# A change to a kernel

A Trainium2 kernel in Tile for eight cores. Each change is traced through the code before it is run; then its result is given, and at the end why.

## The inputs

From the reference program:

~~~python
kernel_name = 'mk_conv_seq_d1_conv_nhwc64_3f3014'
_drawn_inputs = setup_float32
def setup_float32(seed: int = 0):
    np.random.seed(seed)
    _w = jnp.asarray
    def _rec_inputs():
        import jax
        import jax.numpy as jnp
        _gk = jax.random.key(0)
        x = -8.161e-05 + 0.9999 * jax.random.normal(jax.random.fold_in(_gk, 1), (8, 512, 207, 64), jnp.float32)
        return x
    x = _rec_inputs()
    def _L0_conv_setup():
        import jax, jax.numpy as jnp
        import numpy as np
        from jax import lax
        _DEC_LO = np.array([-0.010597401784997278, 0.032883011666982945, 0.030841381835986965, -0.18703481171888114, -0.02798376941698385, 0.6308807679295904, 0.7148465705525415, 0.23037781330885523], dtype=np.float32)
        _DEC_HI = np.array([-0.23037781330885523, 0.7148465705525415, -0.6308807679295904, -0.02798376941698385, 0.18703481171888114, 0.030841381835986965, -0.032883011666982945, -0.010597401784997278], dtype=np.float32)
        _L = 8
        _LEVEL = 3
        _ANA_K = jnp.asarray(np.stack([_DEC_LO[::-1].copy(), _DEC_HI[::-1].copy()]))[:, None, :]
        _SYN_K = jnp.asarray(np.stack([_DEC_LO, _DEC_HI]))[None, :, :]
        def _dwt(sig):
            out = lax.conv_general_dilated(sig[:, None, :], _ANA_K, (2,), [(_L - 2, _L - 1)], dimension_numbers=('NCH', 'OIH', 'NCH'))
            return (out[:, 0], out[:, 1])
        def _idwt(ca, cd):
            lhs = jnp.stack([ca, cd], axis=1)
            out = lax.conv_general_dilated(lhs, _SYN_K, (1,), [(1, 1)], lhs_dilation=(2,), dimension_numbers=('NCH', 'OIH', 'NCH'))
            return out[:, 0]
        key = jax.random.key(0)
        ks = jax.random.split(key, 4)
        B, T, N, D = (8, 512, 207, 64)
        x = jax.random.normal(ks[0], (B, T, N, D), dtype=jnp.float32)
        component_weights = jax.random.normal(ks[1], (_LEVEL + 1, 1, 1, D, 1), dtype=jnp.float32) * 0.2
        proj_w = jax.random.normal(ks[2], (D, D), dtype=jnp.float32) * (1.0 / np.sqrt(D).astype(np.float32))
        proj_b = jax.random.normal(ks[3], (D,), dtype=jnp.float32) * 0.01
        return {'x': x, 'component_weights': component_weights, 'proj_w': proj_w, 'proj_b': proj_b}
    _L0_conv_all = _L0_conv_setup()
    _L0_conv_in = {k: v for k, v in _L0_conv_all.items() if k in ('component_weights', 'proj_w', 'proj_b', )}
    del _L0_conv_all
    return {
        "x": x,
        "L0_conv_component_weights": _L0_conv_in["component_weights"],
        "L0_conv_proj_w": _L0_conv_in["proj_w"],
        "L0_conv_proj_b": _L0_conv_in["proj_b"],
    }
def setup_float32(seed=0):
    import zlib
    import numpy as np
    out = dict(_drawn_inputs(seed))
    spreads = {}
    factors = {'L0_conv_proj_b': 4.73}
    for name, (base, spread) in spreads.items():
        noise = np.random.default_rng([zlib.crc32(name.encode()), seed]).standard_normal(out[name].shape)
        drawn = base * np.exp(spread * noise) if base else spread * noise
        out[name] = jnp.asarray(drawn.astype(out[name].dtype))
    for name, factor in factors.items():
        out[name] = (out[name] * factor).astype(out[name].dtype)
    return out
def setup_inputs():
    return {k: jnp.asarray(v).astype(jnp.bfloat16) for k, v in setup_float32(0).items()}
~~~

## The kernel

This version passes the check below.

~~~python
import numpy as np
import ml_dtypes
from concourse import mybir
import concourse.bass as bass
from concourse.libnrt import (
    PhysicalAddress,
    get_dma_mask_from_physical,
    logical_to_physical_core_id,
)
T, N, D, B = 512, 207, 64, 8
NC = 107
KT = 5
WIDTHS = (14, 14, 27, 52)
PAIRS = [(0, 0), (1, 0), (1, 1), (2, 1), (2, 2), (3, 2), (3, 3), (4, 3)]
BIAS_PAIRS = {(0, 0), (2, 1), (2, 2), (4, 3)}
G = 8
CW = G * D
N0 = 32
NB0 = 25
NS = 4
WORKERS = 7
def input_shard_spec():
    return {}
def _analysis(filt, n):
    m = (n + 13 - 8) // 2 + 1
    a = np.zeros((m, n))
    k = filt[::-1]
    for i in range(m):
        for j in range(8):
            t = 2 * i - 6 + j
            if 0 <= t < n:
                a[i, t] = k[j]
    return a
def _matrices():
    lo = np.array([-0.010597401784997278, 0.032883011666982945, 0.030841381835986965, -0.18703481171888114,
                   -0.02798376941698385, 0.6308807679295904, 0.7148465705525415, 0.23037781330885523], np.float32).astype(np.float64)
    hi = np.array([-0.23037781330885523, 0.7148465705525415, -0.6308807679295904, -0.02798376941698385,
                   0.18703481171888114, 0.030841381835986965, -0.032883011666982945, -0.010597401784997278], np.float32).astype(np.float64)
    l1, h1 = _analysis(lo, T), _analysis(hi, T)
    l2, h2 = _analysis(lo, l1.shape[0]), _analysis(hi, l1.shape[0])
    l3, h3 = _analysis(lo, l2.shape[0]), _analysis(hi, l2.shape[0])
    bands = [l3 @ l2 @ l1, h3 @ l2 @ l1, h2 @ l1, h1]
    a = np.zeros((KT, NC, T))
    off = 0
    for band, w in zip(bands, WIDTHS):
        for k, rows in enumerate(np.array_split(np.arange(band.shape[0]), KT)):
            a[k, off:off + len(rows)] = band[rows]
        off += w
    for k in range(KT):
        for j in range(4):
            assert (k, j) in PAIRS or not a[k, :, j * 128:(j + 1) * 128].any()
    ana = np.zeros((128, len(PAIRS), NC), np.float32)
    syn = np.zeros((NC + 1, len(PAIRS), 128), np.float32)
    for p, (k, j) in enumerate(PAIRS):
        blk = a[k, :, j * 128:(j + 1) * 128]
        ana[:, p, :] = blk.T
        syn[:NC, p, :] = blk
        if (k, j) in BIAS_PAIRS:
            syn[NC, p, :] = 1.0
    return ana.astype(ml_dtypes.bfloat16), syn.astype(ml_dtypes.bfloat16)
def _onehot():
    e = np.zeros((128, KT * NC), np.float32)
    for k in range(KT):
        off = k * NC
        for i, w in enumerate(WIDTHS):
            e[i, off:off + w] = 1.0
            off += w
    return e
def _spans(total, first):
    out, at = [], 0
    while at < total:
        g = first.pop(0) if first else G
        start = min(at, total - g)
        out.append((start, g, at - start))
        at = start + g
    return out
def _worker_chunks():
    return [(True, *c) for c in _spans(NB0, [4, 6])] + [(False, *c) for c in _spans(N, [])]
def _units(chunks):
    return [(0, (0, 1)), (0, (2, 3))] + [(c, (0, 1, 2, 3)) for c in range(1, len(chunks))]
def kernel(tc, ins, outs):
    nc = tc.nc
    bf, f32 = mybir.dt.bfloat16, mybir.dt.float32
    x, out = ins["x"], outs[0]
    cw, pw, pb = (ins["L0_conv_" + k][:] for k in ("component_weights", "proj_w", "proj_b"))
    with tc.high_priority():
        pid = nc.partition_id()
    ana_np, syn_np = _matrices()
    b16 = ml_dtypes.bfloat16
    ana_d = nc.inline_tensor(ana_np, name="ana_c")
    syn_d = nc.inline_tensor(syn_np, name="syn_c")
    misc_d = nc.inline_tensor(np.concatenate([np.eye(128), _onehot()], 1).astype(b16), name="misc_c")
    chunks = _worker_chunks()
    units = _units(chunks)
    R = len(units)
    with (
        tc.sbuf_pool(name="const", bufs=1) as const,
        tc.sbuf_pool(name="slots", bufs=1) as slotp,
        tc.sbuf_pool(name="xin", bufs=6) as xp,
        tc.sbuf_pool(name="ct", bufs=2) as ctp,
        tc.sbuf_pool(name="yout", bufs=4) as yp,
        tc.psum_pool(name="ps1", bufs=2) as ps1p,
        tc.psum_pool(name="ps1b", bufs=1) as ps1bp,
        tc.psum_pool(name="ps2", bufs=2) as ps2p,
        tc.psum_pool(name="ps2b", bufs=1) as ps2bp,
        tc.psum_pool(name="ps3", bufs=2) as ps3p,
    ):
        ana = const.tile([128, len(PAIRS), NC], bf, name="ana")
        syn = const.tile([NC + 1, len(PAIRS), 128], bf, name="syn")
        misc = const.tile([128, 128 + KT * NC], bf, name="misc")
        eye, onehot = misc[:, :128], misc[0:4, 128:]
        pws = const.tile([64, 2, 64], bf, name="pws")
        cws = const.tile([4, 2, 64], bf, name="cws")
        zz = const.tile([128, 128], bf, name="zz")
        zz2 = const.tile([128, 8], bf, name="zz2")
        pblk = const.tile([128, 128], bf, name="pblk")
        scale = const.tile([128, KT, NC], f32, name="scale")
        cps = const.tile([NC + 1, 2, KT, CW], bf, name="cps")
        slots = [[slotp.tile([128, 4 * CW], bf, name=f"slot{w}_{s}") for s in range(NS)] for w in range(WORKERS)]
        nc.vector.memset(zz[:], 0.0)
        nc.scalar.dma_start(out=cws[:], in_=cw.rearrange("l a b d c -> (l a b) (d c)").unsqueeze(1).to_broadcast([4, 2, 64]))
        nc.scalar.dma_start(out=misc[:], in_=misc_d[:])
        nc.scalar.dma_start(out=ana[:], in_=ana_d[:])
        nc.scalar.dma_start(out=pws[:], in_=pw.unsqueeze(1).to_broadcast([64, 2, 64]))
        nc.scalar.dma_start(out=syn[:], in_=syn_d[:])
        nc.gpsimd.dma_start(
            out=cps[NC:NC + 1, :, :, :].rearrange("p b k (g d) -> p (b k g) d", g=G),
            in_=pb.rearrange("(o d) -> o d", o=1).unsqueeze(1).to_broadcast([1, 2 * KT * G, D]),
        )
        def prologue():
            nc.scalar.copy(zz2[:], zz[:, :8])
            nc.vector.memset(pblk[:], 0.0)
            warm = ps3p.tile([128, 128], f32, name="ps3")
            for i in range(34):
                nc.tensor.matmul(warm[:], lhsT=zz[:], rhs=zz[:], start=True, stop=True)
            sa = ps1p.tile([128, 4 * NC], f32, name="a1")
            sb = ps1bp.tile([128, NC], f32, name="b1")
            cw2 = cws[:].rearrange("p a d -> p (a d)")
            nc.tensor.matmul(sa[:], lhsT=cw2, rhs=onehot[:, :4 * NC], start=True, stop=True)
            nc.tensor.matmul(sb[:], lhsT=cw2, rhs=onehot[:, 4 * NC:], start=True, stop=True)
            nc.vector.tensor_copy(scale[:, 0:4, :], sa[:].rearrange("p (k c) -> p k c", k=4))
            nc.vector.tensor_copy(scale[:, 4, :], sb[:])
            pst = ps2p.tile([128, 64], f32, name="a2")
            nc.tensor.matmul(pst[:], lhsT=pws[:].rearrange("p a d -> p (a d)"), rhs=eye[0:64, 0:64], start=True, stop=True)
            nc.vector.tensor_copy(pblk[0:64, 0:64], pst[0:64, :])
            nc.vector.tensor_copy(pblk[64:128, 64:128], pst[64:128, :])
        count = [0]
        def compute(xt, yflat, n):
            cp = cps[:, count[0] % 2]
            count[0] += 1
            gs = n // 2
            cols = n * D
            y = yflat.rearrange("p (j c) -> p j c", j=4)
            ct = ctp.tile([128, 4, KT, NC], bf, name="ct")
            b1 = ps1bp.tile([128, 4, NC], f32, name="b1")
            b2 = ps2bp.tile([NC, 4, 128], f32, name="b2")
            for g in range(gs):
                a1 = ps1p.tile([128, 4, NC], f32, name="a1")
                for p, (k, j) in enumerate(PAIRS):
                    first = p == 0 or PAIRS[p - 1][0] != k
                    last = p == len(PAIRS) - 1 or PAIRS[p + 1][0] != k
                    dst = a1[:, k, :] if k < 4 else b1[:, g, :]
                    nc.tensor.matmul(dst, lhsT=xt[:, j, g * 128:(g + 1) * 128], rhs=ana[:, p, :], start=first, stop=last)
                nc.vector.tensor_tensor(out=ct[:, g, 0:4, :], in0=a1[:], in1=scale[:, 0:4, :], op=mybir.AluOpType.mult)
                nc.vector.tensor_tensor(out=ct[:, g, 4, :], in0=b1[:, g, :], in1=scale[:, 4, :], op=mybir.AluOpType.mult)
                a2 = ps2p.tile([NC, 4, 128], f32, name="a2")
                for k in range(KT):
                    dst = a2[:, k, :] if k < 4 else b2[:, g, :]
                    nc.tensor.matmul(dst, lhsT=ct[:, g, k, :], rhs=pblk[:], start=True, stop=True)
                nc.scalar.copy(cp[0:NC, 0:4, g * 128:(g + 1) * 128], a2[:])
            nc.scalar.copy(cp[0:NC, 4, :cols].rearrange("p (g c) -> p g c", g=gs), b2[:, :gs, :])
            for j in range(4):
                a3 = ps3p.tile([128, CW], f32, name="ps3")
                nc.tensor.matmul(a3[:, :cols], lhsT=eye, rhs=xt[:, j, :cols], start=True, stop=False)
                mine = [p for p in range(len(PAIRS)) if PAIRS[p][1] == j]
                for p in mine:
                    nc.tensor.matmul(a3[:, :cols], lhsT=syn[:, p, :], rhs=cp[:, PAIRS[p][0], :cols], start=False, stop=p == mine[-1])
                if j % 2:
                    nc.scalar.copy(y[:, j, :], a3[:, :cols])
                else:
                    nc.vector.tensor_copy(y[:, j, :], a3[:, :cols])
        def store(eng, b, n0, n, src, c0, js=(0, 1, 2, 3)):
            eng.dma_start(
                out=out[b, js[0] * 128:(js[-1] + 1) * 128, n0 + c0:n0 + n, :].rearrange("(j p) n d -> p j (n d)", p=128),
                in_=src.rearrange("p (j c) -> p j c", j=len(js))[:, :, c0 * D:n * D],
            )
        nsem = WORKERS * NS + NS
        with tc.collective(
            replica_groups=[list(range(8))],
            shared_outs=[s[:] for ws in slots for s in ws],
            sems=nsem,
        ) as cc:
            recv = [[cc.sems[w * NS + s] for s in range(NS)] for w in range(WORKERS)]
            credit = cc.sems[WORKERS * NS:]
            def rank_of(arm):
                return arm.logical % 8
            def phys_of(arm, rank):
                return logical_to_physical_core_id(arm.logical - arm.logical % 8 + rank, arm.node_id_4)
            engines_of = {w: (16 if w < 4 else 8) for w in range(1, 8)}
            def load(src, n):
                xt = xp.tile([128, 4, CW], bf, name="xt")
                nc.sync.dma_start(out=xt[:, :, :n * D], in_=src.rearrange("(j p) n d -> p j (n d)", p=128))
                return xt
            with tc.If(pid == 0) as cmp:
                own = _spans(N0, [4, 6])
                xts = [load(x[0, :, n0:n0 + n, :], n) for n0, n, c0 in own]
                prologue()
                for xt, (n0, n, c0) in zip(xts, own):
                    y = yp.tile([128, 4 * CW], bf, name="y")
                    compute(xt, y[:, :4 * n * D], n)
                    store(nc.scalar, 0, n0, n, y[:, :4 * n * D], c0)
                for i, (c, js) in enumerate(units):
                    b0, n0, n, c0 = chunks[c]
                    s = i % NS
                    for w in range(WORKERS):
                        cc.wait_inc(recv[w][s], engines_of[w + 1], acquire=[slots[w][s][:]])
                        store(nc.sync, 0 if b0 else w + 1, (N0 + w * NB0 if b0 else 0) + n0, n, slots[w][s][:, :len(js) * n * D], c0, js)
                    if i + NS < R:
                        for arm in tc.SwitchCoreId([mybir.EngineType.Pool]):
                            if rank_of(arm) == 0:
                                for w in range(WORKERS):
                                    pa = PhysicalAddress.from_phys(phys_of(arm, w + 1), node_id=arm.node_id_4)
                                    mask = get_dma_mask_from_physical(arm.pa.phys, phys_of(arm, w + 1))
                                    cc.remote_sem_update(credit[s], pid=pa.pnc, routing_id=pa.rid,
                                                         dma_engine_mask=1 << (mask.bit_length() - 1), release=[slots[w][s][:]])
            with cmp.Else():
                def load_chunk(c):
                    b0, n0, n, _ = chunks[c]
                    if b0:
                        return load(x[0, :, bass.ds(pid * NB0 + (N0 - NB0 + n0), n), :], n)
                    return load(x[bass.ds(pid, 1), :, n0:n0 + n, :].rearrange("o t n d -> (o t) n d"), n)
                ahead = 4
                xts = [load_chunk(c) for c in range(ahead)]
                prologue()
                i = 0
                for c, (b0, n0, n, c0) in enumerate(chunks):
                    if c + ahead < len(chunks):
                        xts.append(load_chunk(c + ahead))
                    y = yp.tile([128, 4 * CW], bf, name="y")
                    compute(xts[c], y[:, :4 * n * D], n)
                    while i < R and units[i][0] == c:
                        js = units[i][1]
                        s = i % NS
                        if i >= NS:
                            cc.wait_inc(credit[s], 1, block_collective=True)
                        for arm in tc.SwitchCoreId([mybir.EngineType.Pool]):
                            r = rank_of(arm)
                            if r:
                                dst = phys_of(arm, 0)
                                pa = PhysicalAddress.from_phys(dst, node_id=arm.node_id_4)
                                cc.remote_dma(slots[r - 1][s][:, :len(js) * n * D], y[:, js[0] * n * D:(js[-1] + 1) * n * D],
                                              remote_sem=recv[r - 1][s], pid=pa.pnc, routing_id=pa.rid,
                                              dma_engine_mask=get_dma_mask_from_physical(arm.pa.phys, dst))
                        i += 1
~~~

## The check

Each version is built for the chip and then run in the instruction-level simulator with its race detector on. The run must end, and the outputs must be finite and agree with the reference within bounds. A version can fail by a data race, a semaphore race, a deadlock, NaN or inf, wrong values, a read of memory that it has not written, or a refusal by the build. The simulator fills memory that was never written with NaN and refuses most reads of bytes that still belong to an earlier tile. Tile gives a tile its slot at its first write; tiles of one tag take their slots in the order in which the code first writes them, while other ready work may be reordered; a deadlock over slots is found when the kernel is built.

## Change 1, to the kernel above

~~~diff
--- before.py
+++ after.py
@@ -16,7 +16,7 @@
 G = 8
 CW = G * D
 N0 = 32
-NB0 = 25
+NB0 = 26
 NS = 4
 WORKERS = 7
 def input_shard_spec():
@@ -76,6 +76,8 @@
     return out
 def _worker_chunks():
     return [(True, *c) for c in _spans(NB0, [4, 6])] + [(False, *c) for c in _spans(N, [])]
+def _start(core):
+    return core * 207 // 8
 def _units(chunks):
     return [(0, (0, 1)), (0, (2, 3))] + [(c, (0, 1, 2, 3)) for c in range(1, len(chunks))]
 def kernel(tc, ins, outs):
@@ -83,14 +85,13 @@
     bf, f32 = mybir.dt.bfloat16, mybir.dt.float32
     x, out = ins["x"], outs[0]
     cw, pw, pb = (ins["L0_conv_" + k][:] for k in ("component_weights", "proj_w", "proj_b"))
-    with tc.high_priority():
-        pid = nc.partition_id()
     ana_np, syn_np = _matrices()
     b16 = ml_dtypes.bfloat16
     ana_d = nc.inline_tensor(ana_np, name="ana_c")
     syn_d = nc.inline_tensor(syn_np, name="syn_c")
     misc_d = nc.inline_tensor(np.concatenate([np.eye(128), _onehot()], 1).astype(b16), name="misc_c")
     chunks = _worker_chunks()
+    FIRST = sum(c[0] for c in chunks)
     units = _units(chunks)
     R = len(units)
     with (
@@ -111,28 +112,29 @@
         eye, onehot = misc[:, :128], misc[0:4, 128:]
         pws = const.tile([64, 2, 64], bf, name="pws")
         cws = const.tile([4, 2, 64], bf, name="cws")
-        zz = const.tile([128, 128], bf, name="zz")
+        zz = const.tile([128, CW], bf, name="zz")
         zz2 = const.tile([128, 8], bf, name="zz2")
         pblk = const.tile([128, 128], bf, name="pblk")
         scale = const.tile([128, KT, NC], f32, name="scale")
         cps = const.tile([NC + 1, 2, KT, CW], bf, name="cps")
         slots = [[slotp.tile([128, 4 * CW], bf, name=f"slot{w}_{s}") for s in range(NS)] for w in range(WORKERS)]
-        nc.vector.memset(zz[:], 0.0)
-        nc.scalar.dma_start(out=cws[:], in_=cw.rearrange("l a b d c -> (l a b) (d c)").unsqueeze(1).to_broadcast([4, 2, 64]))
-        nc.scalar.dma_start(out=misc[:], in_=misc_d[:])
-        nc.scalar.dma_start(out=ana[:], in_=ana_d[:])
-        nc.scalar.dma_start(out=pws[:], in_=pw.unsqueeze(1).to_broadcast([64, 2, 64]))
-        nc.scalar.dma_start(out=syn[:], in_=syn_d[:])
-        nc.gpsimd.dma_start(
-            out=cps[NC:NC + 1, :, :, :].rearrange("p b k (g d) -> p (b k g) d", g=G),
-            in_=pb.rearrange("(o d) -> o d", o=1).unsqueeze(1).to_broadcast([1, 2 * KT * G, D]),
-        )
-        def prologue():
+        with tc.manual_schedule():
+            nc.vector.memset(zz[:], 0.0)
+            warm = ps3p.tile([128, CW], f32, name="ps3")
+            for i in range(9):
+                nc.tensor.matmul(warm[:], lhsT=zz[:, :128], rhs=zz[:], start=True, stop=True)
+            nc.scalar.dma_start(out=cws[:], in_=cw.rearrange("l a b d c -> (l a b) (d c)").unsqueeze(1).to_broadcast([4, 2, 64]))
+            nc.scalar.dma_start(out=misc[:], in_=misc_d[:])
+            nc.scalar.dma_start(out=ana[:], in_=ana_d[:])
+            nc.scalar.dma_start(out=pws[:], in_=pw.unsqueeze(1).to_broadcast([64, 2, 64]))
+            nc.scalar.dma_start(out=syn[:], in_=syn_d[:])
+            pid = nc.partition_id()
+            nc.gpsimd.dma_start(
+                out=cps[NC:NC + 1, :, :, :].rearrange("p b k (g d) -> p (b k g) d", g=G),
+                in_=pb.rearrange("(o d) -> o d", o=1).unsqueeze(1).to_broadcast([1, 2 * KT * G, D]),
+            )
             nc.scalar.copy(zz2[:], zz[:, :8])
             nc.vector.memset(pblk[:], 0.0)
-            warm = ps3p.tile([128, 128], f32, name="ps3")
-            for i in range(34):
-                nc.tensor.matmul(warm[:], lhsT=zz[:], rhs=zz[:], start=True, stop=True)
             sa = ps1p.tile([128, 4 * NC], f32, name="a1")
             sb = ps1bp.tile([128, NC], f32, name="b1")
             cw2 = cws[:].rearrange("p a d -> p (a d)")
@@ -179,42 +181,57 @@
                     nc.scalar.copy(y[:, j, :], a3[:, :cols])
                 else:
                     nc.vector.tensor_copy(y[:, j, :], a3[:, :cols])
-        def store(eng, b, n0, n, src, c0, js=(0, 1, 2, 3)):
+        def store(eng, b, n0, end, src, c0, js=(0, 1, 2, 3), n=None):
+            n = n or end
             eng.dma_start(
-                out=out[b, js[0] * 128:(js[-1] + 1) * 128, n0 + c0:n0 + n, :].rearrange("(j p) n d -> p j (n d)", p=128),
-                in_=src.rearrange("p (j c) -> p j c", j=len(js))[:, :, c0 * D:n * D],
+                out=out[b, js[0] * 128:(js[-1] + 1) * 128, n0 + c0:n0 + end, :].rearrange("(j p) n d -> p j (n d)", p=128),
+                in_=src.rearrange("p (j c) -> p j c", j=len(js))[:, :, c0 * D:end * D],
             )
-        nsem = WORKERS * NS + NS
+        def load_chunk(c):
+            b0, n0, n, _ = chunks[c]
+            if b0:
+                src = x[0, :, bass.ds(start + n0, n), :]
+            else:
+                src = x[bass.ds(pid, 1), :, n0:n0 + n, :].rearrange("o t n d -> (o t) n d")
+            xt = xp.tile([128, 4, CW], bf, name="xt")
+            nc.sync.dma_start(out=xt[:, :, :n * D], in_=src.rearrange("(j p) n d -> p j (n d)", p=128))
+            return xt
+        start = (pid * 207) // 8
+        xts = [load_chunk(c) for c in range(FIRST)]
+        ys = []
+        for c in range(FIRST):
+            n = chunks[c][2]
+            ys.append(yp.tile([128, 4 * CW], bf, name="y"))
+            compute(xts[c], ys[c][:, :4 * n * D], n)
+        nsem = WORKERS * NS + NS + 1
         with tc.collective(
             replica_groups=[list(range(8))],
             shared_outs=[s[:] for ws in slots for s in ws],
             sems=nsem,
         ) as cc:
             recv = [[cc.sems[w * NS + s] for s in range(NS)] for w in range(WORKERS)]
-            credit = cc.sems[WORKERS * NS:]
+            credit = cc.sems[WORKERS * NS:WORKERS * NS + NS]
+            hello = cc.sems[WORKERS * NS + NS]
             def rank_of(arm):
                 return arm.logical % 8
             def phys_of(arm, rank):
                 return logical_to_physical_core_id(arm.logical - arm.logical % 8 + rank, arm.node_id_4)
             engines_of = {w: (16 if w < 4 else 8) for w in range(1, 8)}
-            def load(src, n):
-                xt = xp.tile([128, 4, CW], bf, name="xt")
-                nc.sync.dma_start(out=xt[:, :, :n * D], in_=src.rearrange("(j p) n d -> p j (n d)", p=128))
-                return xt
-            with tc.If(pid == 0) as cmp:
-                own = _spans(N0, [4, 6])
-                xts = [load(x[0, :, n0:n0 + n, :], n) for n0, n, c0 in own]
-                prologue()
-                for xt, (n0, n, c0) in zip(xts, own):
-                    y = yp.tile([128, 4 * CW], bf, name="y")
-                    compute(xt, y[:, :4 * n * D], n)
-                    store(nc.scalar, 0, n0, n, y[:, :4 * n * D], c0)
+            with tc.If(pid == 0, preferred_fallthrough_block=False) as cmp:
+                pending = list(range(FIRST))
+                def own():
+                    if pending:
+                        c = pending.pop(0)
+                        _, n0, n, c0 = chunks[c]
+                        last = c == FIRST - 1
+                        store(nc.sync, 0, n0, n - (NB0 - _start(1) if last else 0), ys[c][:, :4 * n * D], c0, n=n)
                 for i, (c, js) in enumerate(units):
+                    own()
                     b0, n0, n, c0 = chunks[c]
                     s = i % NS
                     for w in range(WORKERS):
                         cc.wait_inc(recv[w][s], engines_of[w + 1], acquire=[slots[w][s][:]])
-                        store(nc.sync, 0 if b0 else w + 1, (N0 + w * NB0 if b0 else 0) + n0, n, slots[w][s][:, :len(js) * n * D], c0, js)
+                        store(nc.sync, 0 if b0 else w + 1, (_start(w + 1) if b0 else 0) + n0, n, slots[w][s][:, :len(js) * n * D], c0, js)
                     if i + NS < R:
                         for arm in tc.SwitchCoreId([mybir.EngineType.Pool]):
                             if rank_of(arm) == 0:
@@ -223,21 +240,24 @@
                                     mask = get_dma_mask_from_physical(arm.pa.phys, phys_of(arm, w + 1))
                                     cc.remote_sem_update(credit[s], pid=pa.pnc, routing_id=pa.rid,
                                                          dma_engine_mask=1 << (mask.bit_length() - 1), release=[slots[w][s][:]])
+                cc.wait_inc(hello, WORKERS, block_collective=True)
             with cmp.Else():
-                def load_chunk(c):
-                    b0, n0, n, _ = chunks[c]
-                    if b0:
-                        return load(x[0, :, bass.ds(pid * NB0 + (N0 - NB0 + n0), n), :], n)
-                    return load(x[bass.ds(pid, 1), :, n0:n0 + n, :].rearrange("o t n d -> (o t) n d"), n)
-                ahead = 4
-                xts = [load_chunk(c) for c in range(ahead)]
-                prologue()
+                for arm in tc.SwitchCoreId([mybir.EngineType.Pool]):
+                    if rank_of(arm):
+                        dst = phys_of(arm, 0)
+                        pa = PhysicalAddress.from_phys(dst, node_id=arm.node_id_4)
+                        mask = get_dma_mask_from_physical(arm.pa.phys, dst)
+                        cc.remote_sem_update(hello, pid=pa.pnc, routing_id=pa.rid, dma_engine_mask=1 << (mask.bit_length() - 1))
+                ahead = 3
                 i = 0
                 for c, (b0, n0, n, c0) in enumerate(chunks):
-                    if c + ahead < len(chunks):
-                        xts.append(load_chunk(c + ahead))
-                    y = yp.tile([128, 4 * CW], bf, name="y")
-                    compute(xts[c], y[:, :4 * n * D], n)
+                    while len(xts) < min(len(chunks), max(c, FIRST) + ahead):
+                        xts.append(load_chunk(len(xts)))
+                    if c < FIRST:
+                        y = ys[c]
+                    else:
+                        y = yp.tile([128, 4 * CW], bf, name="y")
+                        compute(xts[c], y[:, :4 * n * D], n)
                     while i < R and units[i][0] == c:
                         js = units[i][1]
                         s = i % NS
~~~

### Trace

1. Hunks in order.
 - `NB0` goes from 25 to 26, and `_start(core)` is new: the batch-0 column split.
 - `pid` moves out of `tc.high_priority()`; `FIRST` counts the batch-0 chunks.
 - `zz` becomes [128, 512]. Warm-up, constant loads and the old `prologue` run once in `tc.manual_schedule()`; `warm` is [128, 512] in tag `ps3`.
 - `store` gains `end` and `n`.
 - `load_chunk` and the first `FIRST` computes move before the collective. Tags `xt`, `y`, `ct` and all PSUM tags are touched outside the If.
 - One more semaphore, `hello`. Core 0 stores from `ys` through `own()` and later waits for hello; workers send hello and reuse `ys`.
 - `ahead` goes from 4 to 3, with a new load loop.

2. Batch-0 columns. `_spans(26, [4, 6])` gives (0,4,0), (4,6,0), (10,8,0), (18,8,0), so `FIRST` is 4. `core * 207 // 8` gives 0, 25, 51, 77, 103, 129, 155, 181. Each core computes 26 columns: core 0 covers 0..25, core 1 25..50, core 2 51..76, and core 7 181..206. From core 1 on, neighbours differ by exactly 26. Only column 25 is computed twice.

3. Does anyone write column 25 twice? Core 0's last chunk passes `n - (NB0 - _start(1) if last else 0)` = 8 - (26 - 25) = 7, so it stores 18..24. Core 1's first chunk stores at `_start(1) + 0` = 25. The source is cut with `ys[c][:, :4 * n * D]`, n = 8, giving rows of 512 elements per j, then `c0 * D:end * D` = 0:448. The destination width is 7*64 = 448. Shapes agree and the writes are disjoint.

4. Load bounds. `start = (pid * 207) // 8`; the largest read is 181 + 18 + 8 = 207, the edge of x. The earlier expression reached 7*25 + 7 + 17 + 8 = 207 as well. Core 0 now runs the dynamic load with start 0, columns 0..25. The other form, `bass.ds(pid, 1)`, is used only for c >= 4, in Else. `start` and `pid` are assigned before the first call of `load_chunk`.

5. Other batches. `_spans(207, [])` gives 25 full chunks and (199, 8, 1), stored from 200. That makes 30 chunks and 31 units. Widths 4, 6, 8 are even, so `gs` is 2, 3, 4 and `cols` is 256, 384, 512. Workers and receiver share `units`, so sizes match for every unit, including the two halves of chunk 0.

6. Warm-up matmul. The output is 512 fp32, 2048 bytes, one bank; the Trainium skill's PSUM page allows one matmul output one bank at most. The stationary operand is `zz[:, :128]`, the moving one 512 wide: legal. `zz` is memset in full first. PSUM tags total 2+1+2+1+2 = 8 banks, unchanged. Tile `warm` has no reader, so its slot frees after the ninth matmul.

7. Manual order. TensorE runs nine warm matmuls, then `sa`, `sb`, `pst`, which wait for `cws`, `misc` and `pws` loaded on scalar. Scalar issues its DMAs before `scalar.copy(zz2...)`, and that needs only `zz`. VectorE memsets `zz`, then `pblk`, then copies out of PSUM. No engine waits on something queued behind it. The GpSimd bias load fills row 107 of `cps`, both buffers, all k; `compute` writes rows 0:107 only. `scale` and `pblk` are completely written.

8. SBUF. `zz` grows by 768 bytes per partition. Slots are 28*4096 = 114688, xin 24576, ct 8560, yout 16384, constants about 19 KiB: near 183 KB against about 208 KiB. It fits.

9. The xt pool, six slots. Four are taken before the If. At c = 0 the target is max(0,4)+3 = 7 tiles: xts[4] and xts[5] take free slots, and xts[6] takes the slot of xts[0], whose last readers are in compute(0), before the If. At c = 5, xts[7] takes the slot of xts[1]; in general xts[c+2] takes that of xts[c-4]. At c = 29 all 30 exist. No xt wait points forward.

10. The y pool, four slots. All four are filled by `ys[0..3]`, outside. In Else at c = 4, `y = yp.tile(...)` needs the slot of `ys[0]`. Its Else readers are the two remote DMAs of units 0 and 1, written before c = 4. Its other reader is core 0's `store` in `own()`, in the If block, which is written earlier still. So every accessor precedes the new first write in code order, and no data cycle arises. Could the release be held until after the whole If/Else? Then c = 4 would never find a slot. The printed lines do not show where a release lands for a tile made outside a branch; this stays the riskiest point, not a shown fault.

11. Remote sends from `ys`. Units 0..4 cover chunks 0..3. Units 0..3 use slots 0..3 without credit; unit 4 waits `credit[0]`. Core 0 at i = 0 drains slot 0 and sends that credit, since 0 + 4 < 31. At the last index, i = 30, it sends none, and i = 26 is the last credit; workers' last wait at i = 30 uses it. Counts balance.

12. Core 0's own stores. `own()` runs at i = 0..3, four chunks, before each receive loop on the sync queue; they read finished `ys` tiles under tracked dependencies. All four are drained from `pending`.

13. `hello`. `nsem` is 28 + 4 + 1 = 33, `credit` is cut to four, `hello` is index 32. Each of seven workers sends one update through a one-bit mask, the same form that meets credit waits of 1. Core 0 waits 7, so no proper subset satisfies it. Workers send before any credit wait, and the send does not depend on core 0's consumption; even an early hello wait on core 0 cannot close a cycle. The semaphore has one wait and no reuse.

14. Buffer parity. `count` is 4 when Else begins, so chunk 4 takes `cps[:, 0]` after chunk 3 took 1. The shared PSUM and `ct` tags continue in code order, with readers all before the branch.

15. Weighing. Column split, shapes, counts and bounds close by arithmetic. The riskiest new access is the write of `y` at c = 4 into the slot of `ys[0]`; its readers are all written ahead of it, closed by `while i < R and units[i][0] == c` for the Else sends. If the release of an outer tile cannot occur within the branch, a build-time slot deadlock would be the first failure. The forecast is a pass, with deadlock the main alternative.

Verdict before the run: it passes the check (chance of passing: 66 in 100).

### Result

The version deadlocked.

~~~text
concourse.bass_interp.DeadlockException: Deadlock detected!
Tile ps3_15897 (needed by I-15898, InstMatmult from kernel.py::176) is waiting for a slot of tag 'ps3' (without tag= or offset=, a tile's tag is its name) of pool 'ps3' (bufs=2); all of that tag's slots are held by ps3_15887, ps3_15892.
Tile xt_18004 (needed by I-18005, InstDMACopy from kernel.py::197) is waiting for a slot of tag 'xt' (without tag= or offset=, a tile's tag is its name) of pool 'xin' (bufs=6); all of that tag's slots are held by xt_13558, xt_13560, xt_13562, xt_16357, xt_16906, xt_17455.
Tile y_15810 (needed by I-15891, InstTensorCopy from kernel.py::183) is waiting for a slot of tag 'y' (without tag= or offset=, a tile's tag is its name) of pool 'yout' (bufs=4); all of that tag's slots are held by y_209, y_270, y_349, y_446.
Tile a2_16959 (needed by I-16960, InstMatmult from kernel.py::171) is waiting for a slot of tag 'a2' (without tag= or offset=, a tile's tag is its name) of pool 'ps2' (bufs=2); all of that tag's slots are held by a2_16923, a2_16941.
Tile b2_17460 (needed by I-17477, InstMatmult from kernel.py::171) is waiting for a slot of tag 'b2' (without tag= or offset=, a tile's tag is its name) of pool 'ps2b' (bufs=1); all of that tag's slots are held by b2_16911.
Tile ct_18007 (needed by I-18019, InstTensorTensor from kernel.py::166) is waiting for a slot of tag 'ct' (without tag= or offset=, a tile's tag is its name) of pool 'ct' (bufs=2); all of that tag's slots are held by ct_16909, ct_17458.
Tile a1_18046 (needed by I-18047, InstMatmult from kernel.py::165) is waiting for a slot of tag 'a1' (without tag= or offset=, a tile's tag is its name) of pool 'ps1' (bufs=2); all of that tag's slots are held by a1_18010, a1_18028.
Tile b1_18557 (needed by I-18567, InstMatmult from kernel.py::165) is waiting for a slot of tag 'b1' (without tag= or offset=, a tile's tag is its name) of pool 'ps1b' (bufs=1); all of that tag's slots are held by b1_18008.
[cut]
~~~

## Trying a fix

The message has `y_15810`, written at kernel.py::183, waiting for tag `y` of `yout` (bufs=4), held by `y_209`, `y_270`, `y_349` and `y_446`. Those four are `ys[0..3]`; `y_15810` is likely the Else tile for c = 4. Step 10 left this open. `own()` reads `ys` in the If arm and the sends read it in Else, so a release after every accessor cannot land inside Else; c = 4 needs it there. The change set this off with `ys.append(yp.tile(...))` before the branch. The `ps3` and `xt` lines likely queue behind that copy; the message is cut. The first `xt` tiles are read only before the If, so they do free. A repair can supply slots beyond the four pinned ones. Eight leave Else its earlier four and keep the shared first computes.

~~~diff
--- before.py
+++ after.py
@@ -100,5 +100,5 @@
         tc.sbuf_pool(name="xin", bufs=6) as xp,
         tc.sbuf_pool(name="ct", bufs=2) as ctp,
-        tc.sbuf_pool(name="yout", bufs=4) as yp,
+        tc.sbuf_pool(name="yout", bufs=8) as yp,
         tc.psum_pool(name="ps1", bufs=2) as ps1p,
         tc.psum_pool(name="ps1b", bufs=1) as ps1bp,
~~~

Four slots stay pinned by `ys` and four rotate in Else, as they did before the change. Each y slot takes 4096 bytes per partition, so the total rises by 16384 from about 183.5 to about 199.9 thousand bytes, below about 208 KiB. The stalls on other tags should vanish with the y stall. The remaining risk is a fault the build never reached, such as the `hello` semaphore or the preloaded chunks; the counts and column bounds close, so a pass is likely. Chance of passing: 83 in 100.

The patched version passed the check.

The pass confirms that four more slots of tag `y` suffice, and that no second fault was hidden in `hello`, the preloads or the column split, as far as the check sees; the patched version was not run on a chip. The patch cures the fault: `ys` keeps its four slots and Else rotates four others. It gives up 16384 bytes per partition. Giving `ys` a tag of its own is another place to mend.

## Why change 1 failed

The rule comes from the build's ordering, and the message and the pass agree with it: a tile's release depends on all its accessors, and an If/Else is ordered as a closed unit. A tile made outside and read in the arms is freed only after the join. In the first kernel each arm made its own `y`, so no outer tile held the tag.

On a chip. The build stops while the instructions are being ordered, so no program exists and nothing reaches a chip.

The trace in hindsight. Step 10 reached the right line, counted four held slots and even asked whether "the release be held until after the whole If/Else". It then set this down as "not a shown fault", arguing that "every accessor precedes the new first write in code order, and no data cycle arises". That treats the two arms as one straight line of code.

Step 15 kept deadlock as the main alternative, but took the access as closed by `while i < R and units[i][0] == c`, which covers only the Else sends. What decides the case is that a release depending on readers in both arms has no place inside Else. The printed lines were enough to count it: `bufs=4`, `FIRST` = 4, `ys[c]` read in both arms, and a fifth `yp.tile` in Else.

Step 9 held the useful contrast: the outer `xts` are last read before the `If`. The counts of 30 chunks, 31 units and about 183 KB of SBUF stand; the patched version needs about 200 KB.

To carry over. When a change makes tiles before an If/Else and reads them in its arms, count them against the tag's `bufs` as held until the join. If they fill the tag, any new tile of that tag first written inside an arm deadlocks the build.
